# A change to a kernel

A Trainium2 kernel in raw Bass. Each change is traced through the code before it is run; then its result is given, and at the end why.

## The inputs

The reference program's inputs, by name, type and shape:

~~~text
x: float32 [32, 64, 256]
ctx_1024: float32 [32, 1601, 256]
L0_xattn_Wq: float32 [256, 256]
L0_xattn_bq: float32 [256]
L0_xattn_Wk: float32 [256, 256]
L0_xattn_bk: float32 [256]
L0_xattn_Wv: float32 [256, 256]
L0_xattn_bv: float32 [256]
L0_xattn_gamma: float32 [256]
L0_xattn_beta: float32 [256]
L0_attn_w_kv: float32 [256, 512]
L0_attn_w_q: float32 [128, 256]
L0_attn_b_q: float32 [128]
L0_attn_w_out: float32 [256, 256]
L0_attn_b_out: float32 [256]
L0_ffn_router_w: float32 [16, 256]
L0_ffn_router_bias: float32 [16]
L0_ffn_up_proj: float32 [16, 256, 128]
L0_ffn_gate_proj: float32 [16, 256, 128]
L0_ffn_down_proj: float32 [16, 128, 256]
L0_ffn_sh_gate: float32 [256, 256]
L0_ffn_sh_up: float32 [256, 256]
L0_ffn_sh_down: float32 [256, 256]
~~~

## The kernel

This version passes the check below. Parts that the changes do not touch are left out, as marked.

~~~python
from contextlib import ExitStack
import concourse.bass as bass
from concourse import mybir
def perceiver_layer(nc, t, out):
    fp32 = mybir.dt.float32
    i32 = mybir.dt.int32
    u32 = mybir.dt.uint32
    ALU = mybir.AluOpType
    ACT = mybir.ActivationFunctionType
    AX = mybir.AxisListType
    x_in, ctx_in = t["x"], t["ctx_1024"]
    NL, NB, D = x_in.shape
    KEYS = ctx_in.shape[1]
    P = 128
    DH = D // P
    TOK = NL * NB
    PAIRS = TOK // P
    KT = KEYS // P
    TAIL = KEYS - KT * P
    KB = -(-KEYS // 512)
    KW = [min(512, KEYS - 512 * kb) for kb in range(KB)]
    LN_EPS = 1e-5
    TG = 2 * (2 * (KB - 1) + 1)
    TGH = TG // 2
    PH = KB // 2
    PV_LATE = 6
    RING = 3
    QD = t["L0_attn_w_q"].shape[0]
    HEADS = 16
    HD = QD // HEADS
    DV = D // HEADS
    NP = NL // 2 + 1
    Q_SCALE = float(DV) ** -0.5
    NG = TOK // P
    GB = P // NL
    CHUNKS = (4, 5, 5, 2)
    ROWS = 4
    KV_RING = 4
    HG = 6
    GROUPS = [(h, min(HG, HEADS - h)) for h in range(0, HEADS, HG)]
    NE, _, HID = t["L0_ffn_up_proj"].shape
    TOPK = 2
    NK = NG * TOPK
    SLOTS = (TOPK * TOK + NE * (P - 1)) // P
    NOWHERE = TOPK * TOK
    ROW = D + 1
    cross = ExitStack()
    with cross:
        def sb(name, shape, dt=fp32):
            return cross.enter_context(nc.sbuf_tensor(name, shape, dt))
        def sem(name):
            return cross.enter_context(nc.semaphore(name))
        bank = [cross.enter_context(nc.psum_tensor(f"bank{n}", [P, 512], fp32)) for n in range(8)]
        mid = nc.dram_tensor("mid", [TOK, 2 * D], fp32).ap()
        rows_dram = nc.dram_tensor("rows_by_expert", [SLOTS * P, ROW], fp32).ap()
        y_dram = nc.dram_tensor("expert_out", [TOPK * TOK, D], fp32).ap()
# ... lines 57 to 118 left out
        UT = sb("UT", [P, DH, P])
# ... lines 120 to 181 left out
        S = bank[0:KB]
        T = bank[4:6]
        U = bank[6]
        M = bank[7]
# ... lines 186 to 290 left out
        before_done = sem("before_done")
        gap_ready = sem("gap_ready")
        gap_exp = sem("gap_exp")
        gap_sum_ready = sem("gap_sum_ready")
        mix_ready = sem("mix_ready")
        tiles_step = sem("tiles_step")
        first_ready = sem("first_ready")
        place_step = sem("place_step")
        place_ready = sem("place_ready")
        expert_step = sem("expert_step")
        dest_ready = sem("dest_ready")
        scattered = sem("scattered")
        shared_up_done = sem("shared_up_done")
        shared_silu = sem("shared_silu")
        shared_hid_ready = sem("shared_hid_ready")
        shared_done = sem("shared_done")
        shared_added = sem("shared_added")
        rowT_done = sem("rowT_done")
        rowT_copied = sem("rowT_copied")
        dest_copied = sem("dest_copied")
        gu_done = sem("gu_done")
        silu_done = sem("silu_done")
        hid_ready = sem("hid_ready")
        hidT_done = sem("hidT_done")
        hidT_copied = sem("hidT_copied")
        down_done = sem("down_done")
        y_ready = sem("y_ready")
        mixed_ready = sem("mixed_ready")
        out_ready = sem("out_ready")
        written = sem("written")
        kv_loaded = [sem(f"kv_loaded{r}") for r in range(KV_RING)]
        row_loaded = [sem(f"row_loaded{r}") for r in range(ROWS)]
        y_sent = [sem(f"y_sent{r}") for r in range(ROWS)]
        y_loaded = [sem(f"y_loaded{n}") for n in range(len(CHUNKS))]
        block = cross.enter_context(nc.Block())
        TGROUPS = [(kb, b, dh) for kb in range(KB - 1) for b in range(2) for dh in range(DH)] \
            + [(KB - 1, b, None) for b in range(2)]
        USES = [("T", n) for n in range(6)] + [("P", 0), ("T", 6), ("T", 7), ("P", 1)] \
            + [("T", n) for n in range(8, 12)] + [("P", 2), ("T", 12), ("T", 13), ("P", 3)]
        LATE_QUERIES = {1: (2, 0), 3: (2, 1), 5: (3, 0), 10: (3, 1)}
        def count_of(use, i):
            kind, n = USES[use]
            mine = sum(1 for m in range(use % 2, use + 1, 2) if USES[m][0] == kind)
            if kind == "T":
                return (t_dve if use % 2 else t_act), i * TGH + mine
            return (probT_dve if use % 2 else probT_act), (i - 1) * PH + mine
        def done_of(use, i):
            kind, n = USES[use]
            return (t_done, i * TG + (n + 1)) if kind == "T" else (probT_done, (i - 1) * KB + (n + 1))
        def copy_of(use):
            (kind, n), of = USES[use], T[use % 2]
            if kind == "P":
                rows, tiles = (P, 4) if n < KB - 1 else (TAIL, 1)
                return probT[0:rows, 4 * n:4 * n + tiles, :].rearrange("p a b -> p (a b)"), of[0:rows, 0:tiles * P]
            kb, b, dh = TGROUPS[n]
            if dh is None:
                return (ctxT[:, b, :, KT * P:KEYS],
                        of[:, 0:DH * P].rearrange("p (d k) -> p d k", d=DH)[:, :, 0:TAIL])
            return ctxT[:, b, dh, kb * 512:(kb + 1) * 512], of[:, :]
        @block.sync
        def _(sp):
            rows = x_in.rearrange("l b c -> (l b) c").rearrange("(i p) c -> p i c", p=P)
            for to, of in ((wq, "L0_xattn_Wq"), (wk, "L0_xattn_Wk")):
                sp.dma_start(to[:, :, :], t[of].rearrange("(k p) f -> p k f", p=P)).then_inc(qk_loaded, 16)
            for n in range(4):
                sp.dma_start(x_all[:, 4 * n:4 * n + 4, :], rows[:, 4 * n:4 * n + 4, :]).then_inc(x_loaded[n], 16)
            def load(i, r):
                pair = ctx_in[bass.ds(2 * i, 2)]
                sp.dma_start(ring[:, r, :, 0:KT, :].rearrange("p b k c -> p b (k c)"),
                             pair[:, 0:KT * P, :].rearrange("b (p k) c -> p b (k c)", k=KT)).then_inc(ctx_loaded[r], 16)
                sp.dma_start(ring[0:TAIL, r, :, KT, :],
                             pair[:, KT * P:KEYS, :].rearrange("b p c -> p b c")).then_inc(ctx_loaded[r], 16)
            def store(k):
                sp.wait_ge(n1_ready, k + 1)
                cols = mid.rearrange("(g q l) c -> l q g c", g=16, q=4)
                for b in range(2):
                    sp.dma_start(cols[bass.ds(2 * k + b, 1)].squeeze(0),
                                 stage[64 * b:64 * b + 64, :, :].rearrange("p a c -> p (a c)")).then_inc(stored, 16)
            sp.sem_inc(stored, 32)
# ... lines 370 to 394 left out
            def load_group(g, r):
                rows = mid[bass.ds(g * P, P)]
                sp.dma_start(kv_in[:, r, :], rows[:, D:2 * D]).then_inc(kv_loaded[r], 16)
                sp.dma_start(x1_all[:, bass.ds(g, 1), :].squeeze(1), rows[:, 0:D]).then_inc(kv_loaded[r], 16)
            def load_expert(e):
                for a, of in enumerate(("gate", "up")):
                    sp.dma_start(w_gu[:, bass.ds(e, 1), :, a * HID:(a + 1) * HID].squeeze(1),
                                 t[f"L0_ffn_{of}_proj"][bass.ds(e, 1)].squeeze(0).rearrange("(k p) h -> p k h", p=P))\
                        .then_inc(experts_loaded, 16)
                sp.dma_start(w_down[:, bass.ds(e, 1), :].squeeze(1), t["L0_ffn_down_proj"][bass.ds(e, 1)].squeeze(0))\
                    .then_inc(experts_loaded, 16)
            BLANKED = SLOTS // (NG - KV_RING)
            def blank_tiles(s, n):
                sp.dma_start(rows_dram[bass.ds(s * P, n * P)].rearrange("(s p) c -> p s c", p=P),
                             blank[:, :].unsqueeze(1).broadcast_to([P, n, ROW])).then_inc(blanked, 16)
# ... lines 410 to 422 left out
            def load_rows(s, r):
                sp.dma_start(row_in[:, r, :], rows_dram[bass.ds(s * P, P), :]).then_inc(row_loaded[r], 16)
# ... lines 425 to 453 left out
        def _(pool):
# ... lines 455 to 488 left out
            for n in range(4):
                part = slice(4 * n, 4 * n + 4)
                pool.wait_ge(x_mv_ready, 4 * n + 4)
                pool.tensor_scalar(x_var[:, part], x_mv[:, part, 1], LN_EPS, None, ALU.add).then_inc(x_var_ready, 1)
                pool.wait_ge(x_var_ready, n + 1)
                pool.tensor_tensor(x_rstd[:, part], x_var[:, part], m_half[:, part], ALU.pow).then_inc(x_rstd_ready, 1)
            def take_q(i, first=False):
                pool.wait_ge(qT_copied, 2 if first else 8)
                pool.tensor_copy(q_now[:, :, :], qT_all[:, :, bass.ds(i * P, P)]).then_inc(q_now_ready, 1)
            def deviation(k, n):
                pool.wait_ge(mv_ready, 2 * k + (n + 1))
                pool.tensor_tensor(var[:, n:n + 1], mv[:, n, 1:2], eps[:, :], ALU.add).then_inc(var_ready, 1)
                pool.wait_ge(var_ready, 2 * k + (n + 1))
                pool.tensor_tensor(rstd[:, n:n + 1], var[:, n:n + 1], m_half[:, 0:1], ALU.pow).then_inc(rstd_ready, 1)
# ... lines 503 to 524 left out
            def keys_by_head(g):
                pool.wait_ge(k2_copied, g + 1)
                pool.tensor_tensor(k_blk, k_T.unsqueeze(2).broadcast_to([P, GB, HEADS, NP]),
                                   k_mask[:, :].unsqueeze(1).unsqueeze(3).broadcast_to([P, GB, HEADS, NP]),
                                   ALU.mult).then_inc(k_blk_ready, 1)
            def deviation2(k):
                pool.wait_ge(mv2_ready, k + 1)
                pool.tensor_tensor(var[:, 0:1], mv[:, 0, 1:2], eps[:, :], ALU.add).then_inc(var2_ready, 1)
                pool.wait_ge(var2_ready, k + 1)
                pool.tensor_tensor(rstd[:, 0:1], var[:, 0:1], m_half[:, 0:1], ALU.pow).then_inc(rstd2_ready, 1)
            def copy_rows(k):
                pool.wait_ge(n2_ready, k + 1)
                pool.tensor_copy(n2_second[:, bass.ds(k, 1), 0:D].squeeze(1), n2_now).then_inc(n2b_ready, 1)
            def with_bias(g):
                pool.wait_ge(xnT2_done, g + 1)
                pool.tensor_tensor(x1_all[:, bass.ds(g, 1), :].squeeze(1), x1_all[:, bass.ds(g, 1), :].squeeze(1),
                                   bout_b[:, :], ALU.add).then_inc(x1b_ready, 1)
            def turn(i, ahead=True, back3=True, back4=True):
                if ahead:
                    with_bias(i)
                if back4:
                    copy_rows(i - 4)
                if ahead:
                    keys_by_head(i)
                if back3:
                    deviation2(i - 3)
            for k in range(TOPK):
                pool.iota(n2[k][:, :, D].bitcast(i32), pattern=[[P, NG]], base=k * TOK, channel_multiplier=1)\
                    .then_inc(dest_ready, 1)
            for i in range(4):
                turn(i, back3=i >= 3, back4=False)
            with pool.Fori(4, NG) as i:
                turn(i)
            for i in range(NG, NG + 4):
                turn(i, ahead=False, back3=i < NG + 3)
                if i == NG:
                    pool.wait_ge(x2_ready, NG - 3)
# ... lines 562 to 570 left out
            for g in range(NG):
                for k in range(TOPK):
                    c = g * TOPK + k
                    pool.indirect_dma_start(rows_dram, bass.IndirectOffsetOnAxis(ap=place_i[:, c:c + 1], axis=0),
                                            n2[k][:, g, :], None).then_inc(scattered, 16)
            def send(s, r):
                pool.wait_ge(y_ready, s + 1)
                pool.indirect_dma_start(y_dram, bass.IndirectOffsetOnAxis(ap=dest[:, s:s + 1], axis=0), y_sb[:, r, :], None,
                                        bounds_check=TOPK * TOK - 1, oob_is_err=False).then_inc(y_sent[r], 16)
            for n in range(SLOTS):
                send(n, n % ROWS)
        @block.scalar
        def _(act):
# ... lines 584 to 600 left out
            act.copy(bqk_col[:, :], bank[3][:, 300:300 + DH]).then_inc(wqk_copied, 1)
            act.copy(bk_row[:, :], bank[3][:, 0:D + 1]).then_inc(bk_row_copied, 1)
            act.wait_ge(wqk_copied, 2)
            def query_block(n, dc):
                act.wait_ge(qT_done, 2 * n + dc + 1)
                act.activation(qT_all[:, dc, 512 * n:512 * n + 512], bank[6 + dc][:, :], ACT.Identity,
                               bias=bqk_col[:, dc:dc + 1]).then_inc(qT_copied, 1)
            for n in range(4):
                for dh in range(DH):
                    act.wait_ge(xnT_done, n + 1)
                    act.copy(xnT[:, n % 2, dh, :], T[dh][:, :]).then_inc(xnT_copied, 1)
                if 1 <= n <= 2:
                    for dc in range(DH):
                        query_block(n - 1, dc)
            for m, to in enumerate((w_outT, sh_gateT, sh_upT, sh_downT)):
                act.wait_ge(prep_done, m + 1)
                act.copy(to[:, :, :].rearrange("p a b -> p (a b)"), bank[m][:, :]).then_inc(prep_copied, 1)
            def copy_out(i, use):
                act.wait_ge(*done_of(use, i))
                act.copy(*copy_of(use)).then_inc(count_of(use, i)[0], 1)
            def exps(i, kb):
                if kb == 0:
                    act.wait_ge(negmax_ready, i + 1)
                act.activation(prob[:, 512 * kb:512 * kb + KW[kb]], S[kb][:, 0:KW[kb]], ACT.Exp, bias=negmax[:, 0:1],
                               accum_out=sums[:, kb:kb + 1]).then_inc(exp_done, 1)
            def UT_evac(i):
                act.wait_ge(UT_done, i + 1)
                act.copy(UT[:, :, :].rearrange("p a b -> p (a b)"), M[:, 0:D]).then_inc(UT_copied, 1)
            def turn(i, ahead=True, back1=True, back2=True, also=None):
                for use in range(0, len(USES), 2):
                    if ahead if USES[use][0] == "T" else back1:
                        copy_out(i, use)
                    for after in (use, use + 1):
                        if also and after in also:
                            query_block(*also[after])
                    if back1 and 1 <= use // 2 <= KB:
                        exps(i - 1, use // 2 - 1)
                    if back2 and use == 10:
                        UT_evac(i - 2)
            turn(0, back1=False, back2=False, also=LATE_QUERIES)
            turn(1, back2=False)
            with act.Fori(2, PAIRS) as i:
                turn(i)
            turn(PAIRS, ahead=False)
            turn(PAIRS + 1, ahead=False, back1=False)
            def turn(i, p, ahead=True, back1=True, back2=True, back3=True, back4=True):
                if ahead:
                    act.wait_ge(xnT2_done, i + 1)
                    act.copy(x_nT.rearrange("p a b -> p (a b)"), bank[0][:, 0:D]).then_inc(xnT2_copied, 1)
                if back2:
                    act.wait_ge(attnT_done, i - 1)
                    act.copy(attnT[0:HG * NP].rearrange("p a b -> p (a b)"), bank[6][0:HG * NP, 0:len(GROUPS) * P])\
                        .then_inc(attnT_copied, 1)
                if ahead:
                    act.wait_ge(q2_done, i + 1)
                    act.activation(q_T[:, p, :], bank[0][:, D:D + P], ACT.Identity, bias=bq2_col[:, 0:1]).then_inc(q2_copied, 1)
                if back3:
                    act.wait_ge(oT_done, i - 2)
                    act.copy(oT.rearrange("p a b -> p (a b)"), bank[4][:, 0:D]).then_inc(oT_copied, 1)
                if back1:
                    act.wait_ge(shifted_ready, i)
                    act.activation(attn, attn, ACT.Exp).then_inc(exp2_done, 1)
                if ahead:
                    act.wait_ge(qN_done, i + 1)
                    act.copy(q_nat.rearrange("p (h d) -> p h d", h=HEADS),
                             bank[1][:, 0:QD].rearrange("p (d h) -> p h d", h=HEADS)).then_inc(qN_copied, 1)
                if back4:
                    act.wait_ge(n2T_done, i - 3)
                    for dh in range(DH):
                        act.copy(n2T[dh][:, bass.ds((i - 4) * P, P)], bank[6][:, dh * P:dh * P + P]).then_inc(n2T_copied, 1)
                    act.copy(n2_first[:, bass.ds(i - 4, 1), 0:D].squeeze(1), n2_now).then_inc(n2a_ready, 1)
            act.wait_ge(rest_loaded, 112)
            for i in range(4):
                turn(i, i % 2, True, i >= 1, i >= 2, i >= 3, False)
            with act.Fori(2, NG // 2) as it:
                for p in range(2):
                    turn(it * 2 + p, p)
            for i in range(NG, NG + 4):
                turn(i, i % 2, False, i < NG + 1, i < NG + 2, i < NG + 3)
                if i >= NG + 2:
# ... lines 681 to 691 left out
            def turn(s, p, ahead=True, back1=True):
                if ahead:
                    act.wait_ge(rowT_done, s + 1)
                    act.copy(rowT[:, p].rearrange("p a b -> p (a b)"), bank[p][:, 0:D]).then_inc(rowT_copied, 1)
                if back1:
                    act.wait_ge(gu_done, s)
                    act.activation(silu_g[:, 1 - p, :], bank[3 - p][:, 0:HID], ACT.Silu).then_inc(silu_done, 1)
            def hidden_out(k, p):
                act.wait_ge(hidT_done, k + 1)
                act.copy(hidT[:, p, :], bank[4 + p][:, 0:P]).then_inc(hidT_copied, 1)
# ... lines 702 to 711 left out
        def _(pe):
# ... lines 713 to 738 left out
            def queries_turned(n):
                pe.wait_ge(xn_ready, 4 * n + 4)
                if n >= 1:
                    pe.wait_ge(xnT_copied, 2 * n)
                for dh in range(DH):
                    for a in range(4):
                        last = pe.transpose(T[dh][:, a * P:a * P + P], xn_all[:, 4 * n + a, dh * P:dh * P + P], ident[:, :])
                last.then_inc(xnT_done, 1)
            def queries_projected(n, dc):
                pe.wait_ge(xnT_copied, 2 * n + 2)
                if n >= 1:
                    pe.wait_ge(qT_copied, 2 * n - 1 + dc)
                for k in range(DH):
                    last = pe.matmul(bank[6 + dc][:, :], wqk[:, k, dc * P:dc * P + P], xnT[:, n % 2, k, :],
                                     start=k == 0, stop=k == DH - 1)
                last.then_inc(qT_done, 1)
# ... lines 755 to 762 left out
            for m, of in enumerate((w_out, sh_gate, sh_up, sh_down)):
# ... lines 764 to 767 left out
                last.then_inc(prep_done, 1)
            def smalls_turned():
                pe.wait_ge(qT_copied, 8)
                for k in range(DH):
                    pe.transpose(M[:, k * QD:k * QD + QD], w_q[:, k * P:k * P + P], ident[:, :])
                    pe.transpose(M[:, 256 + k * NE:256 + k * NE + NE], router_w[:, k * P:k * P + P], ident[0:NE, 0:NE])
                pe.transpose(M[:, 300:300 + NP], w_kv4, ident[0:NP, 0:NP]).then_inc(prep_done, 1)
            def fill(i, r, use):
                (kind, n), to = USES[use], T[use % 2]
                if kind == "P":
                    pe.wait_ge(exp_done, (i - 1) * KB + (n + 1))
                    for a in range(4 if n < KB - 1 else 1):
                        k = 4 * n + a
                        rows = P if k < KT else TAIL
                        last = pe.transpose(to[0:rows, a * P:a * P + P], prob[:, k * P:k * P + rows], ident[:, :])
                    last.then_inc(probT_done, 1)
                    return
                kb, b, dh = TGROUPS[n]
                if dh is None:
                    for d in range(DH):
                        last = pe.transpose(to[:, d * P:d * P + TAIL], ring[0:TAIL, r, b, KT, d * P:d * P + P],
                                            ident[0:TAIL, 0:TAIL])
                else:
                    for a in range(4):
                        last = pe.transpose(to[:, a * P:a * P + P], ring[:, r, b, 4 * kb + a, dh * P:dh * P + P], ident[:, :])
                last.then_inc(t_done, 1)
            def scores(i, kb, dh):
                if dh == 0:
                    uses = [m for m, (kind, n) in enumerate(USES) if kind == "T" and TGROUPS[n][0] == kb]
                    for m in uses[-2:]:
                        pe.wait_ge(*count_of(m, i))
                    if kb == 0:
                        pe.wait_ge(q_now_ready, i + 1)
                for b in range(2):
                    last = pe.matmul(S[kb][64 * b:64 * b + 64, 0:KW[kb]], q_now[:, dh, 64 * b:64 * b + 64],
                                     ctxT[:, b, dh, 512 * kb:512 * kb + KW[kb]], start=dh == 0, stop=dh == DH - 1)
                if dh == DH - 1:
                    last.then_inc(scores_done, 1)
            def weigh(i, r, k):
                rows = P if k < KT else TAIL
                if k % 4 == 0:
                    pe.wait_ge(*count_of(USES.index(("P", k // 4)), i + 1))
                for b in range(2):
                    last = pe.matmul(U[64 * b:64 * b + 64, 0:D], probT[0:rows, k, 64 * b:64 * b + 64],
                                     ring[0:rows, r, b, k, :], start=k == 0, stop=k == KT)
                if k == KT:
                    last.then_inc(pv_done, 1)
            def flip(i):
                pe.wait_ge(Un_ready, i + 1)
                for dh in range(DH):
                    last = pe.transpose(M[:, dh * P:dh * P + P], Un[:, dh * P:dh * P + P], ident[:, :])
                last.then_inc(UT_done, 1)
            def project(i):
                pe.wait_ge(UT_copied, i + 1)
                for k in range(DH):
                    last = pe.matmul(M[:, D:2 * D], UT[:, k, :], wv[:, k, :], start=k == 0, stop=k == DH - 1)
                last.then_inc(res_done, 1)
            AFTER = {m: [("weigh2", PV_LATE + m)] for m in range(5)}
            AFTER[5] = [("weigh2", k) for k in range(PV_LATE + 5, KT + 1)]
            AFTER[7], AFTER[8] = [("scores", 0, 0)], [("scores", 0, 1)]
            AFTER[9] = [("flip",)]
            AFTER[10], AFTER[11] = [("weigh1", 0), ("weigh1", 1)], [("scores", 1, 0)]
            AFTER[12], AFTER[13] = [("scores", 1, 1), ("project",)], [("weigh1", 2)]
            AFTER[14], AFTER[15], AFTER[16] = [("weigh1", 3)], [("scores", 2, 0)], [("scores", 2, 1)]
            AFTER[17] = [("scores", 3, 0), ("scores", 3, 1)] + [("weigh1", k) for k in range(4, PV_LATE)]
            def turn(i, r, round_, ahead=True, back1=True, back2=True, before="all", also=None):
                def there(use, ahead, back1):
                    return ahead if USES[use][0] == "T" else back1
                was = {"all": (True, True), "first": (True, False), "last": (False, True), "none": (False, False)}[before]
                if ahead:
                    pe.wait_ge(ctx_loaded[r], round_ * 32 + 32)
                for use in range(len(USES)):
                    if there(use, ahead, back1):
                        earlier = [(m, i) for m in range(use - 2, -1, -2) if there(m, ahead, back1)] \
                            + [(m, i - 1) for m in range(len(USES) - 2 + use % 2, -1, -2) if there(m, *was)]
                        if earlier:
                            pe.wait_ge(*count_of(*earlier[0]))
                        fill(i, r, use)
                    if also and use in also:
                        queries_projected(*also[use])
                    for what, *args in AFTER.get(use, ()):
                        if what == "scores" and ahead:
                            scores(i, *args)
                        elif what == "weigh1" and back1:
                            if args[0] == 0 and back2:
                                pe.wait_ge(Un_ready, i - 1)
                            weigh(i - 1, (r - 1) % RING, *args)
                        elif what == "weigh2" and back2:
                            weigh(i - 2, (r - 2) % RING, *args)
                        elif what == "flip" and back2:
                            flip(i - 2)
                        elif what == "project" and back2:
                            project(i - 2)
            pe.wait_ge(xnT_copied, 8)
            pe.wait_ge(prep_copied, 4)
            turn(0, 0, 0, back1=False, back2=False, before="none", also=LATE_QUERIES)
            smalls_turned()
            pe.wait_ge(rest_loaded, 112)
            turn(1, 1, 0, back2=False, before="first")
            pe.wait_ge(smalls_ready, 2 * GB + 2)
            turn(2, 2, 0)
            with pe.Fori(0, (PAIRS - RING) // RING) as it:
                for u in range(RING):
                    turn(it * RING + (RING + u), u, it + 1)
            turn(PAIRS - 1, (PAIRS - 1) % RING, (PAIRS - 1) // RING)
            turn(PAIRS, PAIRS % RING, None, ahead=False)
            turn(PAIRS + 1, (PAIRS + 1) % RING, None, ahead=False, back1=False, before="last")
            def rows_in(i, r, round_):
                pe.wait_ge(kv_loaded[r], round_ * 32 + 32)
                for dh in range(DH):
                    last = pe.transpose(bank[0][:, dh * P:dh * P + P], kv_in[:, r, dh * P:dh * P + P], ident[:, :])
                last.then_inc(xnT2_done, 1)
            def values(i, r):
                by_head = kv_in[:, r, :].rearrange("p (v h) -> p h v", h=HEADS)
                for b in range(GB):
                    last = pe.matmul(bank[2 + b // 2][0:HG * NP, (b % 2) * D:(b % 2) * D + D],
                                     w_rep[:, b, :, :].rearrange("p h n -> p (h n)"), by_head, start=True, stop=True)
                last.then_inc(vrep_done, 1)
            def queries(i):
                pe.wait_ge(xnT2_copied, i + 1)
                for k in range(DH):
                    last = pe.matmul(bank[0][:, D:D + P], w_qT[:, k, :], x_nT[:, k, :], start=k == 0, stop=k == DH - 1)
                last.then_inc(q2_done, 1)
            def query_rows(i, p):
                pe.wait_ge(q2_copied, i + 1)
                pe.transpose(bank[1][:, 0:QD], q_T[:, p, :], ident[:, :]).then_inc(qN_done, 1)
            def keys(i):
                pe.wait_ge(qN_copied, i + 1)
                pe.matmul(bank[1][:, QD:QD + GB * NP], q_nat,
                          w_pick[:, :, :].rearrange("p b n -> p (b n)"), start=True, stop=True).then_inc(k2_done, 1)
            def group_scores(k, p):
                pe.wait_ge(k_blk_ready, k + 1)
                for b in range(GB):
                    last = pe.matmul(bank[5][NL * b:NL * b + NL, 0:HEADS * NP], q_T[:, p, NL * b:NL * b + NL],
                                     k_blk[:, b].rearrange("p h n -> p (h n)"), start=True, stop=True)
                last.then_inc(s2_done, 1)
            def attn_turned(k):
                pe.wait_ge(exp2_done, k + 1)
                flat = attn.rearrange("p h n -> p (h n)")
                for j, (h, n) in enumerate(GROUPS):
                    last = pe.transpose(bank[6][0:n * NP, j * P:j * P + P], flat[:, h * NP:(h + n) * NP], ident[:, :])
                last.then_inc(attnT_done, 1)
            def weighted(k, p):
                pe.wait_ge(attnT_copied, k + 1)
                pe.wait_ge(v_blk_ready, k * 2 + 2)
                for b in range(GB):
                    for j, (h, n) in enumerate(GROUPS):
                        last = pe.matmul(bank[7][NL * b:NL * b + NL, h * DV:(h + n) * DV], attnT[0:n * NP, j, NL * b:NL * b + NL],
                                         v_blk[p][0:n * NP, b, h:h + n, :].rearrange("p h v -> p (h v)"), start=True, stop=True)
                last.then_inc(pv2_done, 1)
            def out_turned(k):
                pe.wait_ge(o_copied, k + 1)
                for dh in range(DH):
                    last = pe.transpose(bank[4][:, dh * P:dh * P + P], o_sb[:, dh * P:dh * P + P], ident[:, :])
                last.then_inc(oT_done, 1)
            def out_product(k):
                pe.wait_ge(oT_copied, k + 1)
                for j in range(DH):
                    last = pe.matmul(bank[4][:, D:2 * D], oT[:, j, :], w_outT[:, j, :], start=j == 0, stop=j == DH - 1)
                last.then_inc(proj_done, 1)
            def normed_turned(k):
                pe.wait_ge(n2_ready, k + 1)
                for dh in range(DH):
                    last = pe.transpose(bank[6][:, dh * P:dh * P + P], n2_now[:, dh * P:dh * P + P], ident[:, :])
                last.then_inc(n2T_done, 1)
            def turn(i, r, round_, first=False, ahead=True, back1=True, back2=True, back3=True, back4=True, back5=True):
                p = r % 2
                if ahead:
                    if not first:
                        pe.wait_ge(q2_copied, i)
                    rows_in(i, r, round_)
                if back2:
                    if back5:
                        pe.wait_ge(n2T_copied, i * 2 - 8)
                    attn_turned(i - 2)
                if ahead:
                    if not first:
                        pe.wait_ge(v_blk_ready, i * 2)
                    values(i, r)
                    queries(i)
                if back1:
                    if back2:
                        pe.wait_ge(shifted_ready, i - 1)
                    group_scores(i - 1, 1 - p)
                if back3:
                    if back4:
                        pe.wait_ge(x2_ready, i - 3)
                    out_turned(i - 3)
                if back2:
                    if back3:
                        pe.wait_ge(o_copied, i - 2)
                    weighted(i - 2, p)
                if ahead:
                    if not first:
                        pe.wait_ge(k2_copied, i)
                    query_rows(i, p)
                if back4:
                    if back5:
                        pe.wait_ge(n2T_copied, i * 2 - 8)
                    normed_turned(i - 4)
                if back3:
                    out_product(i - 3)
                if ahead:
                    keys(i)
# ... lines 972 to 980 left out
            def router(blocks):
                for k in range(DH):
                    for n in blocks:
                        last = pe.matmul(bank[0][NL * n:NL * n + NL, :], router_T[:, k, :], n2T[k][:, 512 * n:512 * n + 512],
                                         start=k == 0, stop=k == DH - 1)
                last.then_inc(logitsT_done, 1)
            def router_turned(blocks, n):
                pe.wait_ge(logitsT_copied, n)
                lo, hi = NL * blocks[0], NL * blocks[-1] + NL
                for a in range(4):
                    last = pe.transpose(bank[7][:, a * P + lo:a * P + hi], logitsT[lo:hi, a * P:a * P + P], ident[lo:hi, lo:hi])
                last.then_inc(logits_done, 1)
            def shared_half(q, a, hc):
                if q >= 1:
                    pe.wait_ge(shared_hid_ready if a else shared_silu, DH * (q - 1) + hc + 1)
                w = sh_upT if a else sh_gateT
                for k in range(DH):
                    last = pe.matmul(bank[1 + DH * a + hc][:, :], w[:, k, hc * P:hc * P + P],
                                     n2T[k][:, 512 * q:512 * q + 512], start=k == 0, stop=k == DH - 1)
                last.then_inc(shared_up_done, 1)
            for i in range(NG, NG + 4):
                turn(i, i % KV_RING, None, False, False, i < NG + 1, i < NG + 2, i < NG + 3)
                if i == NG + 1:
                    router((0, 1, 2))
# ... lines 1005 to 1015 left out
            def shared_up(q):
                for a in range(2):
                    for hc in range(DH):
                        shared_half(q, a, hc)
            def shared_down(q):
                pe.wait_ge(shared_hid_ready, DH * q + DH)
                for a in range(4):
                    m = 4 * q + a
                    if m >= 2:
                        pe.wait_ge(shared_added, m - 1)
                    for hc in range(DH):
                        last = pe.matmul(bank[5 + m % 2][:, 0:D], sh_hid[:, q % 2, hc, a * P:a * P + P], sh_downT[:, hc, :],
                                         start=hc == 0, stop=hc == DH - 1)
                    last.then_inc(shared_done, 1)
# ... lines 1030 to 1041 left out
            def load_experts(round_):
                pe.load(expert_now, experts_i[0:1, bass.ds(round_ * ROWS, ROWS)])
            def next_experts(round_):
                for old, now in zip(expert_old, expert_now[2:]):
                    pe.reg_mov(old, now)
                load_experts(round_)
                up = [pe.snap(reg, min_val=0, max_val=NE - 1) for reg in expert_now]
                return up, [pe.snap(reg, min_val=0, max_val=NE - 1) for reg in expert_old] + up[0:2]
            def expert_of(s):
                return pe.value_load(experts_i[0:1, s + 1:s + 2], min_val=0, max_val=NE - 1)
            def rows_T(s, r, round_):
                pe.wait_ge(row_loaded[r], round_ * 16 + 16)
                for dh in range(DH):
                    last = pe.transpose(bank[r % 2][:, dh * P:dh * P + P], row_in[:, r, dh * P:dh * P + P], ident[:, :])
                last.then_inc(rowT_done, 1)
            def gate_up(s, p, e):
                pe.wait_ge(rowT_copied, s + 1)
                for k in range(DH):
                    last = pe.matmul(bank[2 + p][:, 0:2 * HID], rowT[:, p, k, :], w_gu[:, bass.ds(e, 1), k, :].squeeze(1),
                                     start=k == 0, stop=k == DH - 1)
                last.then_inc(gu_done, 1)
            def hidden_T(s, p):
                pe.wait_ge(hid_ready, s + 1)
                pe.transpose(bank[4 + p][:, 0:P], hid[:, p, :], ident[:, :]).then_inc(hidT_done, 1)
            def back(s, p, e, first=False):
                pe.wait_ge(hidT_copied, s + 1)
                if not first:
                    pe.wait_ge(y_ready, s - 1)
                pe.matmul(bank[6 + p][:, 0:D], hidT[:, p, :], w_down[:, bass.ds(e, 1), :].squeeze(1), start=True, stop=True)\
                    .then_inc(down_done, 1)
            def turn(s, r, round_, ahead=True, back1=True, back2=True, back3=True, back5=True, experts=None):
                p = r % 2
                if ahead:
                    rows_T(s, r, round_)
                if back1:
                    gate_up(s - 1, 1 - p, experts[0][r] if experts else expert_of(s - 1))
                if back3:
                    back(s - 3, 1 - p, experts[1][r] if experts else expert_of(s - 3), first=not back5)
                if back2:
                    hidden_T(s - 2, p)
            pe.wait_ge(expert_step, 4)
# ... lines 1083 to 1098 left out
        def _(dve):
            def x_statistics(n):
                dve.wait_ge(x_loaded[n], 16)
                for a in range(4 * n, 4 * n + 4):
                    dve.bn_stats(x_stats[:, a, :], x_all[:, a, :]).then_inc(x_stat_ready, 1)
                for a in range(4 * n, 4 * n + 4):
                    dve.wait_ge(x_stat_ready, a + 1)
                    dve.bn_aggr(x_mv[:, a, :], x_stats[:, a, :]).then_inc(x_mv_ready, 1)
            def x_normed(n):
                dve.wait_ge(x_rstd_ready, n + 1)
                for a in range(4 * n, 4 * n + 4):
                    dve.tensor_scalar(xn_all[:, a, :], x_all[:, a, :], x_mv[:, a, 0:1], x_rstd[:, a:a + 1],
                                      ALU.subtract, ALU.mult).then_inc(xn_ready, 1)
            def small_operands():
                dve.wait_ge(prep_done, 5)
                dve.wait_ge(zeroed, 6)
                for b in range(GB):
                    mine = slice(NL * b, NL * b + NL)
                    dve.tensor_copy(w_pick[mine, b, :], M[mine, 300:300 + NP]).then_inc(smalls_ready, 1)
                    dve.tensor_copy(w_rep[mine, b, :, :], M[mine, 300:300 + NP].unsqueeze(1).broadcast_to([NL, HG, NP]))\
                        .then_inc(smalls_ready, 1)
                dve.tensor_copy(w_qT[:, :, :].rearrange("p a b -> p (a b)"), M[:, 0:DH * QD]).then_inc(smalls_ready, 1)
                dve.tensor_copy(router_T[:, :, 0:NE], M[:, 256:256 + DH * NE].rearrange("p (k e) -> p k e", k=DH))\
                    .then_inc(smalls_ready, 1)
# ... lines 1123 to 1130 left out
            def copy_out(i, use):
                dve.wait_ge(*done_of(use, i))
                dve.tensor_copy(*copy_of(use)).then_inc(count_of(use, i)[0], 1)
            def block_max(i, kb):
                dve.wait_ge(scores_done, i * KB + (kb + 1))
                dve.tensor_reduce(blockmax[:, kb:kb + 1], S[kb][:, 0:KW[kb]], AX.X, ALU.max).then_inc(blockmax_ready, 1)
            def row_max(i):
                dve.wait_ge(blockmax_ready, i * KB + KB)
                dve.tensor_reduce(rowmax[:, :], blockmax[:, :], AX.X, ALU.max).then_inc(rowmax_ready, 1)
                dve.wait_ge(rowmax_ready, i + 1)
                dve.tensor_tensor(topped[:, :], rowmax[:, :], shift[:, bass.ds(i, 1)], ALU.add).then_inc(topped_ready, 1)
                dve.wait_ge(topped_ready, i + 1)
                dve.tensor_tensor(negmax[:, :], shift[:, bass.ds(i, 1)], topped[:, :], ALU.subtract).then_inc(negmax_ready, 1)
            def row_sum(k):
                dve.wait_ge(exp_done, k * KB + KB)
                dve.tensor_reduce(rowsum[:, :], sums[:, :], AX.X, ALU.add).then_inc(rowsum_ready, 1)
                dve.wait_ge(rowsum_ready, k + 1)
                dve.reciprocal(rinv[:, :], rowsum[:, :]).then_inc(rinv_ready, 1)
            def normalise(k):
                dve.wait_ge(pv_done, k + 1)
                dve.wait_ge(rinv_ready, k + 1)
                dve.tensor_scalar(Un[:, :], U[:, 0:D], rinv[:, 0:1], None, ALU.mult).then_inc(Un_ready, 1)
            def residual(k):
                dve.wait_ge(res_done, k + 1)
                dve.tensor_tensor(res[:, :], M[:, D:2 * D], xn_all[:, bass.ds(k, 1), :].squeeze(1), ALU.add).then_inc(res_ready, 1)
                dve.wait_ge(res_ready, k + 1)
                dve.bn_stats(stats[:, 0, :], res[:, :]).then_inc(stat_ready, 1)
                dve.wait_ge(stat_ready, 2 * k + 1)
                dve.tensor_copy(seen[:, :], stats[:, 0, 0:1])
                dve.bn_aggr(mv[:, 0, :], stats[:, 0, :]).then_inc(mv_ready, 1)
                dve.wait_ge(mv_ready, 2 * k + 1)
                dve.scalar_tensor_tensor(scaled[:, :], res[:, :], mv[:, 0, 0:1], gamma_b[:, :],
                                         ALU.subtract, ALU.mult).then_inc(scaled_ready, 1)
            def first_norm(k):
                dve.wait_ge(scaled_ready, k + 1)
                dve.wait_ge(rstd_ready, 2 * k + 1)
                dve.wait_ge(stored, k * 32 + 32)
                dve.scalar_tensor_tensor(stage[:, 0, :], scaled[:, :], rstd[:, 0:1], x_all[:, bass.ds(k, 1), :].squeeze(1),
                                         ALU.mult, ALU.add).then_inc(x1_ready, 1)
                dve.wait_ge(x1_ready, k + 1)
                dve.bn_stats(stats[:, 1, :], stage[:, 0, :]).then_inc(stat_ready, 1)
                dve.wait_ge(stat_ready, 2 * k + 2)
                dve.tensor_copy(seen[:, :], stats[:, 1, 0:1])
                dve.bn_aggr(mv[:, 1, :], stats[:, 1, :]).then_inc(mv_ready, 1)
            def second_norm(k):
                dve.wait_ge(rstd_ready, 2 * k + 2)
                dve.tensor_scalar(stage[:, 1, :], stage[:, 0, :], mv[:, 1, 0:1], rstd[:, 1:2],
                                  ALU.subtract, ALU.mult).then_inc(n1_ready, 1)
            def turn(i, ahead=True, back1=True, back2=True, back3=True):
                for use in range(1, len(USES), 2):
                    if ahead if USES[use][0] == "T" else back1:
                        copy_out(i, use)
                    if use == 3 and back3:
                        first_norm(i - 3)
                    if use == 5 and back2:
                        normalise(i - 2)
                    if use == 9:
                        if back1:
                            row_sum(i - 1)
                        if ahead:
                            block_max(i, 0)
                        if back3:
                            second_norm(i - 3)
                    if use == 13:
                        if ahead:
                            block_max(i, 1)
                        if back2:
                            residual(i - 2)
                if ahead:
                    block_max(i, 2)
                    block_max(i, 3)
                    row_max(i)
            for a in range(PAIRS):
                if a >= 1:
                    dve.wait_ge(dot_ready, a)
                dve.tensor_tensor_reduce(out=dotted[:, :], in0=xn_all[:, a, :], in1=bk_row[:, 0:D], scale=1.0,
                                         scalar=bk_row[:, D:D + 1], op0=ALU.mult, op1=ALU.add,
                                         accum_out=shift[:, a:a + 1]).then_inc(dot_ready, 1)
            dve.wait_ge(dot_ready, PAIRS)
            dve.sem_inc(shift_ready, PAIRS)
            turn(0, back1=False, back2=False, back3=False)
            small_operands()
            turn(1, back2=False, back3=False)
            dve.wait_ge(rest_loaded, 112)
            dve.wait_ge(xnb_ready, 2)
            turn(2, back3=False)
            with dve.Fori(3, PAIRS) as i:
                turn(i)
            turn(PAIRS, ahead=False)
            turn(PAIRS + 1, ahead=False, back1=False)
            turn(PAIRS + 2, ahead=False, back1=False, back2=False)
            scores_ = bank[5][:, 0:HEADS * NP].rearrange("p (h n) -> p h n", h=HEADS)
            wide = [P, HEADS, NP]
            def shifted(k):
                dve.wait_ge(s2_done, k + 1)
                dve.tensor_reduce(head_max[:, :], scores_, AX.X, ALU.max).then_inc(head_max_ready, 1)
                dve.wait_ge(head_max_ready, k + 1)
                dve.tensor_tensor(attn, scores_, head_max[:, :].unsqueeze(2).broadcast_to(wide), ALU.subtract)\
                    .then_inc(shifted_ready, 1)
            def normed(k, first=False):
                dve.wait_ge(rstd2_ready, k + 1)
                if not first:
                    dve.wait_ge(n2T_done, k)
                    dve.wait_ge(n2a_ready, k)
                    dve.wait_ge(n2b_ready, k)
                dve.tensor_scalar(n2_now, x2_all[:, bass.ds(k, 1), :].squeeze(1),
                                  mv[:, 0, 0:1], rstd[:, 0:1], ALU.subtract, ALU.mult).then_inc(n2_ready, 1)
            def head_sums(k):
                dve.wait_ge(exp2_done, k + 1)
                dve.tensor_reduce(head_sum[:, :], attn, AX.X, ALU.add).then_inc(head_sum_ready, 1)
            def head_inverse(k):
                dve.wait_ge(head_sum_ready, k + 1)
                dve.wait_ge(o_copied, k)
                dve.reciprocal(head_inv[:, :], head_sum[:, :]).then_inc(head_inv_ready, 1)
            def divided(k):
                dve.wait_ge(pv2_done, k + 1)
                dve.wait_ge(head_inv_ready, k + 1)
                dve.tensor_tensor(o_sb.rearrange("p (v h) -> p h v", h=HEADS), bank[7][:, 0:D].rearrange("p (h v) -> p h v", v=DV),
                                  head_inv[:, :].unsqueeze(2).broadcast_to([P, HEADS, DV]), ALU.mult).then_inc(o_copied, 1)
            def values_by_head(i, p):
                rows = HG * NP
                dve.wait_ge(vrep_done, i + 1)
                for a in range(2):
                    dve.tensor_tensor(v_blk[p][0:rows, 2 * a:2 * a + 2],
                                      bank[2 + a][0:rows, :].rearrange("p (b h v) -> p b h v", b=2, h=HEADS),
                                      v_mask[0:rows, :].unsqueeze(1).unsqueeze(3).broadcast_to([rows, 2, HEADS, DV]),
                                      ALU.mult).then_inc(v_blk_ready, 1)
            def keys_out(i):
                dve.wait_ge(k2_done, i + 1)
                dve.tensor_copy(k_T, bank[1][:, QD:QD + GB * NP].rearrange("p (b n) -> p b n", b=GB)).then_inc(k2_copied, 1)
            def summed(k):
# ... lines 1262 to 1270 left out
                dve.bn_aggr(mv[:, 0, :], stats[:, 0, :]).then_inc(mv2_ready, 1)
            def turn(i, p, ahead=True, back1=True, back2=True, back3=True, back4=True):
                if back4:
                    normed(i - 4, first=back4 == "first")
                if back1:
                    shifted(i - 1)
                if ahead:
                    if back2:
                        dve.wait_ge(pv2_done, i - 1)
                    values_by_head(i, p)
                    if back1:
                        dve.wait_ge(k_blk_ready, i)
                    keys_out(i)
                if back1:
                    head_sums(i - 1)
                if back2:
                    divided(i - 2)
                if back1:
                    if back2:
                        head_inverse(i - 1)
                    else:
                        dve.wait_ge(head_sum_ready, i)
                        dve.reciprocal(head_inv[:, :], head_sum[:, :]).then_inc(head_inv_ready, 1)
                if back3:
                    summed(i - 3)
            dve.wait_ge(masks_ready, 11)
# ... lines 1297 to 1303 left out
            def top_values(n, first, size):
                dve.wait_ge(logits_done, n)
                by_block = [P, size, GB, NE]
                last = slice(first, first + size)
                dve.tensor_tensor(logits.rearrange("p (n a) e -> p n a e", n=4)[:, last],
                                  bank[7][:, :].rearrange("p (a n e) -> p n a e", a=4, e=NL)[:, last, :, 0:NE],
                                  rbias_b[:, :].unsqueeze(1).unsqueeze(1).broadcast_to(by_block), ALU.add).then_inc(logits_ready, 1)
                dve.wait_ge(logits_ready, n)
                for g in range(4 * first, 4 * (first + size)):
                    dve.max(best[:, g, :], logits[:, g, :]).then_inc(best_ready, 1)
            def top_places(first, size):
                for g in range(4 * first, 4 * (first + size)):
                    dve.wait_ge(best_ready, g + 1)
                    dve.max_index(best_at[:, g, :], best[:, g, :], logits[:, g, :]).then_inc(best_at_ready, 1)
# ... lines 1318 to 1322 left out
            def shared_hidden(q):
                for hc in range(DH):
                    dve.wait_ge(shared_silu, DH * q + hc + 1)
                    dve.wait_ge(shared_up_done, 2 * DH * q + DH + hc + 1)
                    if q >= 2:
                        dve.wait_ge(shared_done, 4 * (q - 1))
                    dve.tensor_tensor(sh_hid[:, q % 2, hc, :], bank[1 + DH + hc][:, :], sh_silu[:, hc, :], ALU.mult)\
                        .then_inc(shared_hid_ready, 1)
            def shared_add(q):
                for m in range(4 * q, 4 * q + 4):
                    dve.wait_ge(shared_done, m + 1)
                    dve.tensor_tensor(x2_all[:, m, :], x2_all[:, m, :], bank[5 + m % 2][:, 0:D], ALU.add).then_inc(shared_added, 1)
# ... lines 1335 to 1348 left out
            dve.wait_ge(before_done, 1)
            dve.tensor_scalar(tiles_i[:, :], bank[0][:, 0:NE], float(P - 1), None, ALU.add).then_inc(tiles_step, 1)
            dve.wait_ge(tiles_step, 1)
            dve.tensor_single_scalar(tiles_h[:, :], tiles_i[:, :], P.bit_length() - 1, ALU.logical_shift_right).then_inc(tiles_step, 1)
# ... lines 1353 to 1375 left out
            dve.wait_ge(expert_step, 2)
            dve.tensor_scalar(expert_m[:, :], expert_f[:, :], float(NE - 1), None, ALU.min).then_inc(expert_step, 1)
            dve.wait_ge(expert_step, 3)
            dve.tensor_copy(experts_i[:, 1:SLOTS + 2], expert_m[:, :]).then_inc(expert_step, 1)
# ... lines 1380 to 1383 left out
            dve.wait_ge(gap_exp, 1)
            dve.tensor_scalar(gap_s[:, :], gap_e[:, :], 1.0, None, ALU.add).then_inc(gap_sum_ready, 1)
            dve.wait_ge(gap_sum_ready, 1)
            dve.reciprocal(mix[:, 0, :], gap_s[:, :]).then_inc(mix_ready, 1)
            dve.wait_ge(mix_ready, 1)
            dve.tensor_tensor(mix[:, 1, :], gap_e[:, :], mix[:, 0, :], ALU.mult).then_inc(mix_ready, 1)
            def dest_of(s, r, round_):
                dve.wait_ge(row_loaded[r], round_ * 16 + 16)
                dve.tensor_copy(dest[:, bass.ds(s, 1)], row_in[:, r, D:ROW].bitcast(u32)).then_inc(dest_copied, 1)
            def hidden(s, p):
                dve.wait_ge(silu_done, s + 1)
                dve.tensor_tensor(hid[:, p, :], bank[2 + p][:, HID:2 * HID], silu_g[:, p, :], ALU.mult).then_inc(hid_ready, 1)
            def result(s, r, round_, first=False):
                if not first:
                    dve.wait_ge(y_sent[r], round_ * 16)
                dve.wait_ge(down_done, s + 1)
                dve.tensor_copy(y_sb[:, r, :], bank[6 + r % 2][:, 0:D]).then_inc(y_ready, 1)
            def turn(s, r, round_, first=False):
                dest_of(s, r, round_)
                hidden(s - 1, (r - 1) % 2)
                result(s - 3, (r - 3) % ROWS, round_ - (1 if r < 3 else 0), first)
# ... lines 1405 to 1432 left out
_INS = ["x", "ctx_1024", "L0_xattn_Wq", "L0_xattn_bq", "L0_xattn_Wk", "L0_xattn_bk", "L0_xattn_Wv", "L0_xattn_bv",
# ... lines 1434 to 1436 left out
def kernel(**inputs):
# ... lines 1438 to 1443 left out
    for name in _INS:
        a = _np.ascontiguousarray(inputs[name])
        arrays[f"in_{name}_dram"] = a
        tensors[name] = nc.dram_tensor(f"in_{name}_dram", a.shape, _mybir.dt.from_np(a.dtype), kind="ExternalInput").ap()
    shape = inputs["x"].shape
    out = nc.dram_tensor("out_dram", shape, _mybir.dt.from_np(_np.dtype("float32")), kind="ExternalOutput").ap()
# ... lines 1450 to 1453 left out
~~~

## The check

Each version is built for the chip and then run in the instruction-level simulator with its race detector on. The run must end, and the outputs must be finite and agree with the reference within bounds. A version can fail by a data race, a semaphore race, a deadlock, NaN or inf, wrong values, a read of memory that it has not written, or a refusal by the build. The simulator fills memory that was never written with NaN and refuses most reads of bytes that still belong to an earlier tile. The race detector takes semaphore waits and drains, with what follows from them, as order. Queue order serves between TensorE's matmuls and transposes, except in the row-tile case below; on another engine it does not order a compute instruction's write after an earlier compute instruction's read, whatever the distance. It also counts as data races, when nothing orders them, two engines on one PSUM bank and 32-partition quadrant, reads included; two matmuls from different row tiles of one tiling mode into one bank and quadrant; and two Pool instructions in which different Q7 cores both read or both write the same 16 partitions, the cores being counted from each operand's start partition. A wait on an engine's compute instruction covers its earlier compute instructions. Most reads of SBUF or PSUM bytes last written under another tensor's name are refused, padding included.

## Change 1, to the kernel above

~~~diff
--- before.py
+++ after.py
@@ -327,7 +327,7 @@
             + [(KB - 1, b, None) for b in range(2)]
         USES = [("T", n) for n in range(6)] + [("P", 0), ("T", 6), ("T", 7), ("P", 1)] \
             + [("T", n) for n in range(8, 12)] + [("P", 2), ("T", 12), ("T", 13), ("P", 3)]
-        LATE_QUERIES = {1: (2, 0), 3: (2, 1), 5: (3, 0), 10: (3, 1)}
+        LATE_QUERIES = ({1: (2, 0), 3: (2, 1)}, {0: (3, 0), 2: (3, 1)})
         def count_of(use, i):
             kind, n = USES[use]
             mine = sum(1 for m in range(use % 2, use + 1, 2) if USES[m][0] == kind)
@@ -637,8 +637,8 @@
                         exps(i - 1, use // 2 - 1)
                     if back2 and use == 10:
                         UT_evac(i - 2)
-            turn(0, back1=False, back2=False, also=LATE_QUERIES)
-            turn(1, back2=False)
+            turn(0, back1=False, back2=False, also=LATE_QUERIES[0])
+            turn(1, back2=False, also=LATE_QUERIES[1])
             with act.Fori(2, PAIRS) as i:
                 turn(i)
             turn(PAIRS, ahead=False)
@@ -833,6 +833,7 @@
             def turn(i, r, round_, ahead=True, back1=True, back2=True, before="all", also=None):
                 def there(use, ahead, back1):
                     return ahead if USES[use][0] == "T" else back1
+                smalls_after = None
                 was = {"all": (True, True), "first": (True, False), "last": (False, True), "none": (False, False)}[before]
                 if ahead:
                     pe.wait_ge(ctx_loaded[r], round_ * 32 + 32)
@@ -845,6 +846,10 @@
                         fill(i, r, use)
                     if also and use in also:
                         queries_projected(*also[use])
+                        if also[use] == (3, 1):
+                            smalls_after = use + 4
+                    if smalls_after == use:
+                        smalls_turned()
                     for what, *args in AFTER.get(use, ()):
                         if what == "scores" and ahead:
                             scores(i, *args)
@@ -860,10 +865,9 @@
                             project(i - 2)
             pe.wait_ge(xnT_copied, 8)
             pe.wait_ge(prep_copied, 4)
-            turn(0, 0, 0, back1=False, back2=False, before="none", also=LATE_QUERIES)
-            smalls_turned()
+            turn(0, 0, 0, back1=False, back2=False, before="none", also=LATE_QUERIES[0])
             pe.wait_ge(rest_loaded, 112)
-            turn(1, 1, 0, back2=False, before="first")
+            turn(1, 1, 0, back2=False, before="first", also=LATE_QUERIES[1])
             pe.wait_ge(smalls_ready, 2 * GB + 2)
             turn(2, 2, 0)
             with pe.Fori(0, (PAIRS - RING) // RING) as it:
~~~

### Trace

1. The hunks, in order.
 - Hunk 1: `LATE_QUERIES` becomes a pair of dicts. Blocks (2,0) and (2,1) stay at uses 1 and 3. Blocks (3,0) and (3,1) move from uses 5 and 10 of the first dict to uses 0 and 2 of the second. This touches banks 6 and 7, `qT_all`, `qT_done`, `qT_copied`.
 - Hunk 2: ScalarE passes `LATE_QUERIES[0]` to turn 0 and `LATE_QUERIES[1]` to turn 1.
 - Hunk 3: the PE turn gets `smalls_after = None`.
 - Hunk 4: after block (3,1), `smalls_after = use + 4`, and `smalls_turned()` is issued at that use. This touches bank 7 (`M`) and `prep_done`.
 - Hunk 5: the call of `smalls_turned()` between PE turns 0 and 1 goes, and PE turns 0 and 1 take the two dicts.

2. Query blocks against their own waits. For n = 3, `pe.wait_ge(qT_copied, 2 * n - 1 + dc)` asks for 5 and 6. The first two blocks give 4, and (2,0), (2,1) in ScalarE turn 0 give 5 and 6. Bank 6 is therefore read by `query_block(2,0)` before (3,0) overwrites it, and bank 7 likewise. `query_block(3, dc)` waits for `qT_done` 7 and 8, which PE raises at uses 0 and 2 of turn 1. The order of blocks is the same on both engines.

3. Does ScalarE reach those blocks? In its turn 1, use 0 does `copy_out(1, 0)`, then `for after in (use, use + 1)` meets key 0 and runs (3,0). Use 2 does `copy_out(1, 2)`, then key 2 runs (3,1), and then `exps(0, 0)`. PE's fill of use 2 waits for the copy of use 0, which ScalarE gives before `query_block(3,0)`. `qT_copied` reaches 8 with no circle between these two engines.

4. Could GpSimd's `take_q(1)`, with its wait for `qT_copied` 8, come too late? PE needs `q_now_ready` 2 at `AFTER[7]`, the scores of turn 1, after uses 0 and 2 have issued both late projections. That wait by itself can be met; pair 0 uses `first=True` and needs only 2. The Pool lines that call `take_q` are left out, so their exact place is not used here.

5. Is bank 6 shared unsafely with `weigh(0, ...)` at use 10 of turn 1? Its first matmul waits `count_of(USES.index(("P", 0)), 1)`. That is use 6, even, so `probT_act` 1, which ScalarE raises at its use 6, later than both query blocks. A wait on that instruction covers the earlier bank reads, so the order stands.

6. Where does `smalls_turned` fall now? (3,1) sits at use 2, so `smalls_after` is 6, and it equals `use` after the fill of use 6 in turn 1. In turn 0 the dict has no (3,1), so the value stays None, and later turns have `also=None`. The call happens once. Its `pe.wait_ge(qT_copied, 8)` is met by step 3, and turn 1 has no `back2`, so `flip` and `project` do not touch `M`.

7. Who consumes its increment? `.then_inc(prep_done, 1)` on its last transpose is the fifth. The preceding loop over `(w_out, sh_gate, sh_up, sh_down)` gives four, matching ScalarE's `act.wait_ge(prep_done, m + 1)` for m = 0 to 3. VectorE has `small_operands()`, which begins `dve.wait_ge(prep_done, 5)`. The VectorE stream is:
 `turn(0, back1=False, back2=False, back3=False)`
 `small_operands()`
 `turn(1, back2=False, back3=False)`
 No hunk alters these lines. VectorE thus starts none of its turn 1 copies until PE has issued use 6 of turn 1 and the smalls after it. Does PE need a VectorE copy of turn 1 before use 6?

8. Count the uses. `USES` has T0 to T5 at indices 0 to 5, P0 at 6, T6 and T7 at 7 and 8, P1 at 9, T8 to T11 at 10 to 13, P2 at 14, T12 and T13 at 15 and 16, P3 at 17. `scores` runs over blocks 0 to 3 and `block_max` likewise, so KB is 4, `TG` = 14 and `TGH` = 7. The odd T uses are 1, 3, 5, 7, 11, 13, 15, seven in all, so after its turn 0 VectorE leaves `t_dve` at 7.

9. PE in turn 1, by hand.
 - Use 0: `before="first"` gives `was` = (True, False), so the wait is for the last even T copy of turn 0. It is met. Fill T[0], then (3,0).
 - Use 1: nothing earlier in this turn; the last odd T use of turn 0 is 15, wanting `t_dve` 7. It is met. Fill T[1].
 - Use 2: wants the ScalarE copy of use 0. It is met. Fill T[0], then (3,1).
 - Use 3: `range(use - 2, -1, -2)` gives m = 1 with i = 1, so `earlier[0]` is (1, 1). `count_of(1, 1)` is `t_dve`, 1 * 7 + 1 = 8. PE waits for `t_dve` at 8.

10. Who raises `t_dve` to 8? Only VectorE's `copy_out(1, 1)`, the first action of its turn 1, which stands behind `dve.wait_ge(prep_done, 5)` in the same stream. `prep_done` 5 comes from PE after use 6, which stands behind use 3 in PE's stream. PE waits on VectorE and VectorE on PE. Before the change `smalls_turned()` stood ahead of PE turn 1, so the fifth `prep_done` needed no VectorE copy of turn 1.

11. Could another source break the circle? An even-numbered copy cannot, since `count_of` picks `t_act` or `probT_act` for those. A stray extra `prep_done` increment in the left-out lines 755 to 767 would have to come besides the four banks ScalarE counts. With an early one, ScalarE's `act.wait_ge(prep_done, m + 1)` would no longer match bank m, and the passing order puts exactly the smalls fifth.

12. Does something else fail first? In turn 0 VectorE's `block_max` and `row_max(0)` need `scores(0, ...)`, which PE issues through `AFTER[17]` with the first query block only, so VectorE does finish turn 0 and arrives at `small_operands`. The `rest_loaded` wait now precedes the smalls, which only adds order. Banks 6 and 7 were ordered in steps 2, 5 and 6, so no race shows ahead of the stop.

13. Weighing. The circle of steps 7 to 10 does not depend on timing: PE stops at use 3 of turn 1, VectorE at the first wait of `small_operands`, and ScalarE, GpSimd and the loads run dry behind them. The forecast is a run that never ends.

Verdict before the run: it deadlocks (chance of passing: 2 in 100).

### Result

The version deadlocked.

~~~text
DeadlockException: Deadlock detected!
simulate(): machine quiescent with 41 timeline(s) still parked — deadlock:
  core 0 I-1138: parked on SemWait { wait: SyncWait { sync_type: semaphore, id: 130, ant_name: Some("t_done"), wait_mode: sem_ge_imm, wait_value: Some(19), wait_reg: None }, receive_overhead_ns: 8 }
  core 0 I-1679: parked on SemWait { wait: SyncWait { sync_type: semaphore, id: 132, ant_name: Some("t_dve"), wait_mode: sem_ge_imm, wait_value: Some(8), wait_reg: None }, receive_overhead_ns: 29 }
[cut]
~~~

## Trying a fix

Step 10 found this circle: `t_dve` 8 is PE's wait at use 3 of turn 1. `t_done` 19 (14 + 5) is ScalarE waiting for use 4. The message is cut before VectorE's wait. `small_operands` must follow VectorE's turn 1 copies; moving it keeps the changed PE order.

~~~diff
--- before.py
+++ after.py
@@ -1214,6 +1214,6 @@
             dve.sem_inc(shift_ready, PAIRS)
             turn(0, back1=False, back2=False, back3=False)
+            turn(1, back2=False, back3=False)
             small_operands()
-            turn(1, back2=False, back3=False)
             dve.wait_ge(rest_loaded, 112)
             dve.wait_ge(xnb_ready, 2)
~~~

VectorE now raises `t_dve` 8 without `prep_done` 5, so PE reaches use 6 and issues the smalls. PE needs `smalls_ready` only before turn 2, and bank 7 has no other use in turn 1, so the later reads of `M` stay ordered. The remaining risk is a left-out line that needs `smalls_ready` during turn 1, or a fault that the stop hid; neither looks likely. Chance of passing: 88 in 100.

The patched version passed the check.

The run confirms that the circle is gone and that no second fault stood behind it in the simulator; the patched version was not run on a chip. The patch cures the fault and gives up having the small operands ready before VectorE's turn 1: PE's turn 2, which waits for `smalls_ready`, now also waits for the whole of that turn, `row_max(1)` included. "bank 7 has no other use in turn 1" is false: block (3,1) uses it there, before the smalls. "must follow" is too strong: issuing the smalls at use 2 would also break the circle, and with the changed PE order kept, only VectorE's copies of uses 1 and 3 have to come before `small_operands`, since PE waits for no other copy of VectorE's turn 1 before the smalls.

## Why change 1 failed

The deciding rule is in the code: each engine runs its stream in order, so two waits that each stand ahead of the increment the other needs are never met. Before the change `smalls_turned()` stood ahead of PE's turn 1, which kept the two apart. A chip would hang too, though not run there; the Trainium skill's page on debugging hangs lists unsatisfiable semaphore waits as a cause.

The trace in hindsight. Steps 7 to 10 decided it, and they hold. Step 11 partly rested on left-out lines (the transposes before the fifth `prep_done`), and the result settles that no stray increment broke the circle. Step 4 left the place of `take_q` open; the patched version settles, for the simulator only, that it stops nothing. Step 12 names only `AFTER[17]` for the scores of pair 0; that entry issues those of block 3, and the entries from `AFTER[7]` to `AFTER[16]` issue the earlier ones. Its conclusion that VectorE finishes turn 0 stands.

To carry over. When a producer is moved later in one engine's stream, behind a wait for another engine's increment, check whether that other engine waits for the producer, directly or through further engines, ahead of that increment in its own stream.
